# A change to a kernel

A Trainium2 kernel in raw Bass. Each change is traced through the code before it is run; then its result is given, and at the end why.

## The inputs

The reference program's inputs, by name, type and shape:

~~~text
L0_attn_z: float32 [4, 1024, 128]
L0_attn_ln_scale: float32 [128]
L0_attn_ln_bias: float32 [128]
L0_attn_w_qkv: float32 [128, 384]
L0_attn_w_proj: float32 [128, 128]
L0_attn_b_proj: float32 [128]
L0_ffn_W_r: float32 [128, 128]
L0_ffn_W_k: float32 [128, 128]
L0_ffn_W_v: float32 [128, 128]
L0_ffn_mu_r: float32 [128]
L0_ffn_mu_k: float32 [128]
L1_attn_W_attn: float32 [128, 384]
L1_attn_W_proj: float32 [128, 128]
L1_ffn_Wg: float32 [8, 128]
L1_ffn_W1: float32 [8, 128, 512]
L1_ffn_b1: float32 [8, 512]
L1_ffn_W2: float32 [8, 512, 128]
L1_ffn_b2: float32 [8, 128]
~~~

## The kernel

This version passes the check below. Parts that the changes do not touch are left out, as marked.

~~~python
import concourse.bass as bass
from concourse import mybir
from contextlib import ExitStack
F32 = mybir.dt.float32
BF16 = mybir.dt.bfloat16
I32 = mybir.dt.int32
ALU = mybir.AluOpType
ACT = mybir.ActivationFunctionType
AX = mybir.AxisListType
P = 128
B, T, D, H, HD = 4, 1024, 128, 16, 8
NT = B * T // P
# ... lines 13 to 16 left out
ROWS = NPART * NPART * HD
KROWS = 96
XROWS = ROWS + NPART
HQ = 4
QUADS = B * H // HQ
LM = 64
PAIRS = H // 2
NPAIR = B * PAIRS
E, TOPK = 8, 2
CAP = int(round(TOPK * B * T * 1.05 / E))
ENTRIES = TOPK * B * T
# ... lines 28 to 32 left out
BANK = 512
class Link:
    def __init__(self, eng, sem, turn=None, per=0, start=0):
        self.eng, self.sem, self.turn, self.per, self.n = eng, sem, turn, per, start
    def __call__(self, ins):
        self.n += 1
        ins.then_inc(self.sem, 1)
        self.eng.wait_ge(self.sem, self.n if self.turn is None else self.turn * self.per + self.n)
    def end(self):
        assert self.n == self.per, self.n
def at(turn, per, k):
    return turn * per + k
def over_last(ap, n):
    return ap.unsqueeze(2).broadcast_to([ap.shape[0], ap.shape[1], n])
class Program:
    pass
def make(nc, ctx, ins):
# ... lines 50 to 53 left out
    g.sb = lambda name, shape, dt=F32: ctx.enter_context(nc.sbuf_tensor(name, shape, dt))
    sems = {}
    def sem(name):
        if name not in sems:
            sems[name] = nc.alloc_semaphore(name=name)
        return sems[name]
# ... lines 60 to 67 left out
    g.sem, g.clear, g.release = sem, clear, release
    g.dram = lambda name, shape, dt=F32: nc.dram_tensor(name, shape, dt, kind="Internal").ap()
    g.ps = ctx.enter_context(nc.psum_tensor("psum", [P, 8 * BANK], F32))
    g.bank = lambda k, n=1: g.ps[:, k * BANK:(k + n) * BANK]
    g.X = g.sb("x_res", [P, NT, D])
# ... lines 73 to 75 left out
    g.ident = g.sb("ident", [P, P])
# ... lines 77 to 85 left out
    g.cols = g.sb("cols", [P, 8])
# ... lines 87 to 90 left out
    g.q_ops = g.dram("q_ops", [QUADS, HQ, NPART, HD, T], BF16)
    g.k_ops = g.dram("k_ops", [QUADS, HQ, 2 * NPART - 1, HD, T], BF16)
    g.v_ops = g.dram("v_ops", [QUADS, P, HQ, TB * 2 * HD])
    g.av_out = g.dram("av_out", [QUADS, HQ, 2 * HD, T])
# ... lines 95 to 99 left out
def rows_times(nc, dst, lhs, rhs):
    n = rhs.shape[1]
    for t in range(TB):
        last = nc.tensor.matmul(dst[:, t * n:(t + 1) * n], lhs[:, t * P:(t + 1) * P], rhs, start=True, stop=True)
    return last
def wide(nc, dst, lhs, rhs):
    for j in range(T // BANK):
        last = nc.tensor.matmul(dst[:, j * BANK:(j + 1) * BANK], lhs, rhs[:, j * BANK:(j + 1) * BANK],
                                start=True, stop=True)
    return last
def fold(link, nc, tmp, dst, src, op):
    n = src.shape[1]
    link(nc.gpsimd.tensor_tensor(tmp[:, 0:n, 0:4], src[:, :, 0:4], src[:, :, 4:8], op))
# ... lines 113 to 118 stand in the diff
SLOTS = 3
DUOS = 2 * QUADS
MROWS = 64
MAXES = 2 * TB
ITEMS = MAXES + 1
LATE = 2
T_GROUP = 5
LEAD = ITEMS + LATE - 2 * T_GROUP
EARLY = 1
RECS = B - 1
# ... lines 129 to 135 left out
def project(g, dst, oT, which=range(TB)):
    for t in which:
        last = g.nc.tensor.matmul(dst[:, t * P:(t + 1) * P], oT[:, t * P:(t + 1) * P], g.wproj0[:, :],
                                  start=True, stop=True)
    return last
def layer0_inputs(g):
    nc, sem = g.nc, g.sem
# ... lines 143 to 153 left out
        sb = lambda name, shape, dt=F32: mem.enter_context(nc.sbuf_tensor(name, shape, dt))
# ... lines 155 to 173 left out
    with nc.Block() as block:
        @block.vector
        def _(dve):
            def stats(b):
                dve.wait_ge(sem(f"a_x{b}"), 16)
                for t in range(TB):
                    nc.vector.bn_stats(st[:, b, t, :], g.X[:, b * TB + t, :]).then_inc(sem("a_stats"), 1)
# ... lines 181 to 184 left out
                nc.vector.tensor_scalar(v8[:, b, :], mv[:, b, :, 1], EPS, None, ALU.add).then_inc(sem("a_var"), 1)
            def xn(b):
                dve.wait_ge(sem("a_rstd"), b + 1)
                for t in range(TB):
                    nc.vector.tensor_scalar(g.XN[:, b * TB + t, :], g.X[:, b * TB + t, :], mv[:, b, t, 0:1],
                                            rstd[:, b, t:t + 1], ALU.subtract, ALU.mult).then_inc(sem("a_xn"), 1)
# ... lines 191 to 208 left out
            def first_maximum(n):
                dve.wait_ge(sem("b_max_scores"), n + 1)
                pair = g.bank(2 * (n % 2), 2).rearrange("p (h x) -> p h x", h=2)
                nc.vector.reduce_max(g.mx[:, 0, :, n // 2, n % 2], pair, AX.X).then_inc(sem("b_max_done"), 1)
            nc.vector.memset(xnT[:, 0:1], 0.0).then_inc(sem("a_const"), 1)
            dve.wait_ge(sem("masks_set"), 1)
            link = Link(dve, sem("dve_step"))
# ... lines 216 to 232 left out
            nc.vector.tensor_copy(g.b1T[:, :], g.bank(5)[:, 0:E * HC]).then_inc(sem("w_ready"), 1)
# ... lines 234 to 261 left out
            for c in range(SLOTS):
                nc.vector.memset(g.v0[c][:, HQ * P:], 0.0).then_inc(sem("b_rows_set"), 1)
        @block.gpsimd
        def _(pool):
            link = Link(pool, sem("pool_step"))
            link(nc.gpsimd.memset(g.ident[:, :], 0.0))
            nc.gpsimd.affine_select(out=g.ident[:, :], in_=g.ident[:, :], compare_op=ALU.not_equal, fill=1.0,
                                    base=0, pattern=[[-1, P]], channel_multiplier=1).then_inc(sem("ident_set"), 1)
            link(nc.gpsimd.memset(g.headmask[:, :], float(LM) / T))
            link(nc.gpsimd.affine_select(out=g.headmask[:, :], in_=g.headmask[:, :], compare_op=ALU.is_ge,
                                         fill=0.0, base=0, pattern=[[-HD, H]], channel_multiplier=1))
            link(nc.gpsimd.affine_select(out=g.headmask[:, :], in_=g.headmask[:, :], compare_op=ALU.is_ge,
                                         fill=0.0, base=HD - 1, pattern=[[HD, H]], channel_multiplier=-1))
            nc.gpsimd.memset(g.eps_pow[:, :], -0.5).then_inc(sem("masks_set"), 1)
            g.pool_steps = link.n
            nc.gpsimd.memset(vs[:, :, :, HD:2 * HD], 1.0).then_inc(sem("a_const"), 1)
            pool.wait_ge(sem("a_const"), 2)
            link = Link(pool, sem("a_r28_step"))
# ... lines 280 to 294 left out
        def _(act):
            def keep_xnT(b):
                act.wait_ge(sem("a_xT_ps"), b + 1)
                act.activation(xnT[:, 1:T + 1], D0, ACT.Copy).then_inc(sem("a_xnT"), 1)
# ... lines 299 to 305 left out
            for b in range(B):
                for j, src in enumerate((D2, D3)):
# ... lines 308 to 310 left out
                    act.activation(part[j][0][:, :], src, ACT.Copy).then_inc(sem("a_part1"), 1)
# ... lines 312 to 314 left out
                act.activation(vs[:, :, :, 0:HD].rearrange("p h n d -> p n h d"),
                               D0.rearrange("p (n h d) -> p n h d", h=H, d=HD), ACT.Copy).then_inc(sem("a_vs"), 1)
# ... lines 317 to 320 left out
                for j in range(2):
# ... lines 322 to 324 left out
                    act.activation(part[j][1][:, :], res[j][:, :], ACT.Copy).then_inc(sem("a_part2"), 1)
# ... lines 326 to 337 left out
        def _(pe):
# ... lines 339 to 367 left out
            for b in range(B):
# ... lines 369 to 384 left out
                for t in range(TB):
                    dst = D1[:, t * P:(t + 1) * P]
# ... lines 387 to 404 left out
        def _(sp):
            xin = g.x_in.rearrange("b (n p) d -> p (b n) d", p=P)
            def load_x(b):
                sp.dma_start(g.X[:, b * TB:(b + 1) * TB, :], xin[:, b * TB:(b + 1) * TB, :]).then_inc(sem(f"a_x{b}"), 16)
# ... lines 409 to 447 left out
def load_quad(g, sp, quad, c):
    def moved(dst, src):
        sp.dma_start(dst, src).then_inc(g.sem(f"b_loaded{c}"), 16)
# ... lines 451 to 473 left out
def layer0_attention(g):
    nc, sem = g.nc, g.sem
    with ExitStack() as mem:
        sb = lambda name, shape, dt=F32: mem.enter_context(nc.sbuf_tensor(name, shape, dt))
# ... lines 478 to 485 left out
        den = sb("d_den", [P, T])
# ... lines 487 to 492 left out
    S = g.bank(0, 2)
# ... lines 494 to 496 left out
    through = lambda kb: 2 * (kb + 1) + (kb >= T_GROUP)
    upto = lambda d, kb: min(len(seq), ITEMS * (d + 1) - 1 + LEAD + through(kb))
    with nc.Block() as block:
        @block.vector
        def _(dve):
            def item(n):
                d, i = seq[n]
                dve.wait_ge(sem("b_max_scores"), n + 1)
                if i is not None:
                    pair = g.bank(2 * (n % 2), 2).rearrange("p (h x) -> p h x", h=2)
                    nc.vector.reduce_max(mx[:, d % 2, :, i // 2, i % 2], pair, AX.X).then_inc(sem("b_max_done"), 1)
                    if i == MAXES - 1:
                        dve.wait_ge(sem("b_max_done"), n + 1)
                        nc.vector.reduce_max(m[:, d % 2, :], mx[:, d % 2, :, :, :].rearrange("p h t a -> p (h t) a"),
                                             AX.X).then_inc(sem("b_m"), 1)
# ... lines 512 to 521 left out
            for d in range(DUOS):
# ... lines 523 to 525 left out
                if 0 <= b < RECS and d % 8 == 3:
                    dve.wait_ge(sem("d_dens"), 16 * (b + 1))
                    nc.vector.reciprocal(dens[:, b, :], dens[:, b, :]).then_inc(sem("d_recs"), 1)
                if 0 <= b < EARLY and d % 8 == 7:
                    dve.wait_ge(sem("d_loaded"), 32 * (b + 1))
                    nc.vector.tensor_tensor(oT[:, b, :], num[:, :], den[:, :], ALU.mult).then_inc(sem("d_oT"), 1)
            link = Link(dve, sem("d_step"))
            for b in range(EARLY):
                mine = slice(b * TB, (b + 1) * TB)
                dve.wait_ge(sem("d_s"), len(PROJECT_AT) * (b + 1))
                dve.wait_ge(sem("d_biased"), b + 1)
                nc.vector.tensor_tensor(t1[:, :, :], tiles(S), g.XN[:, mine, :], ALU.add).then_inc(sem("d_t1"), 1)
# ... lines 538 to 545 left out
                nc.vector.tensor_scalar(v8, ss8, 1.0 / D, EPS, ALU.mult, ALU.add).then_inc(sem("d_var"), 1)
# ... lines 547 to 549 left out
        def _(act):
            def evacuate(d):
# ... lines 552 to 554 left out
                act.activation(acc[:, d % 2, :], AV, ACT.Copy).then_inc(sem("b_acc"), 1)
# ... lines 556 to 567 left out
        def _(pe):
# ... lines 569 to 592 left out
            def project_piece(piece):
# ... lines 594 to 597 left out
                project(g, S, oT[:, 0, :], range(piece * n, (piece + 1) * n)).then_inc(sem("d_s"), 1)
# ... lines 599 to 601 left out
            for d in range(DUOS):
                s, p = d // 2 % SLOTS, d % 2
                pe.wait_ge(sem("b_m_loaded"), 16 * NPART * (d + 1))
                for kb in range(TB):
                    if d == DUOS - 1 and kb in PROJECT_AT:
                        project_piece(PROJECT_AT.index(kb))
                    for i in range(4):
                        n, h, half = 4 * (TB * d + kb) + i, 2 * p + i // 2, i % 2
# ... lines 610 to 620 left out
        def _(pool):
# ... lines 622 to 628 left out
            def load_sums(b):
                for s in range(2):
                    pool.wait_ge(sem(f"b_stored{s}"), 16 * 4 * 4 * (b + 1))
                src = g.av_out[b * 4:b * 4 + 4, :, HD, :].rearrange("q h (c t) -> (q h) c t", t=P)
                pool.dma_start(dens[:, b, :], src).then_inc(sem("d_dens"), 16)
# ... lines 634 to 637 left out
            def load_values(b):
                pool.wait_ge(sem("d_recs_kept"), 16 * (b + 1))
                if b < EARLY:
                    if b:
                        pool.wait_ge(sem("d_oT"), b)
                    src = g.av_out[b * 4:b * 4 + 4, :, 0:HD, :].rearrange("q h d t -> (q h) d t")
                    pool.dma_start(num[:, :], src).then_inc(sem("d_loaded"), 16)
                    src = g.recs[b:b + 1, :, :].rearrange("a h t -> (a h) t").unsqueeze(1).broadcast_to([H, HD, T])
                    pool.dma_start(den[:, :], src).then_inc(sem("d_loaded"), 16)
# ... lines 647 to 665 left out
        def _(sp):
            def store_maxima(d):
                for i in range(NPART):
# ... lines 669 to 672 left out
                    dst = q[d // 2 % SLOTS][ROWS + i:ROWS + i + 1, 2 * (d % 2):2 * (d % 2) + 2, :]
                    sp.dma_start(dst.rearrange("r h (t x) -> r (h t) x", x=P), neg[:, i, :])\
                      .then_inc(sem("b_m_loaded"), 16)
            def store_values(d):
                sp.wait_ge(sem("b_acc"), d + 1)
                for i in range(4):
                    dst = g.av_out[d // 2, 2 * (d % 2) + i // 2, :, i % 2 * BANK:(i % 2 + 1) * BANK]
                    sp.dma_start(dst, acc[32 * i:32 * i + 2 * HD, d % 2, :]).then_inc(sem(f"b_stored{d % 2}"), 16)
# ... lines 681 to 711 left out
VL = D + E
def layer0_outputs(g):
    nc, sem = g.nc, g.sem
    g.LG = g.sb("logits", [P, NT, E])
    g.KS = g.sb("k_softmax", [P, NPAIR, LM])
    g.NV = g.sb("nv", [P, NPAIR, HD])
# ... lines 718 to 721 left out
    g.oh = g.sb("r_onehot", [P, TOPK, NT, E])
# ... lines 723 to 725 left out
    g.upper = g.sb("r_upper", [P, P])
    g.ones = g.sb("r_ones", [P, P])
    g.iint = g.sb("r_iota_int", [P, E + TOPK * NT], I32)
    g.iof = g.sb("r_iota", [P, E + TOPK * NT])
    with ExitStack() as mem:
        sb = lambda name, shape, dt=F32: mem.enter_context(nc.sbuf_tensor(name, shape, dt))
        dens = sb("c_dens", [P, P])
        num = sb("c_num", [P, T])
        den = sb("c_den", [P, T])
# ... lines 735 to 746 left out
        kx = sb("c_kx", [P, HQ, 2, LM])
# ... lines 748 to 760 left out
    NVT = lambda r: D0[:, BANK + r * P:BANK + (r + 1) * P]
    vl_at = lambda t: slice((1 + t // 3) * BANK + t % 3 * VL, (1 + t // 3) * BANK + (t % 3 + 1) * VL)
    strip = lambda p: slice(32 * (p // 2), 32 * (p // 2) + 32)
    landmarks = lambda p: qlm[strip(p), 2 * (p % 2):2 * (p % 2) + 2, :].rearrange("p h n -> p (h n)")
    place = lambda p: next(2 * c + pair.index(p) for c, pair in enumerate(COUPLES) if p in pair)
    mine = lambda n: slice(n * TB, (n + 1) * TB)
    with nc.Block() as block:
        @block.vector
        def _(dve):
            def router(part):
                link = Link(dve, sem("dve_step"), start=g.dve_steps)
                iota8 = g.iof[:, 0:E].unsqueeze(1).broadcast_to([P, NT, E])
                spread = lambda ap: over_last(ap, E)
                gates, gx, oh, idx, rsum = g.gates, g.gx, g.oh, g.idx, g.rsum
# ... lines 775 to 798 left out
            front = Link(dve, sem("c_norm"))
            def norm(n, part):
                done = n - EARLY + 1
                if part == 0:
                    dve.wait_ge(sem("c_s"), done)
                    nc.vector.tensor_tensor(t1[:, :, :], tiles(D3), g.XN[:, mine(n), :], ALU.add).then_inc(sem("c_t1"), 1)
# ... lines 805 to 813 left out
                if part == 3:
                    front(nc.vector.reduce_sum(ss8, t1[:, :, :], AX.X))
                    nc.vector.tensor_scalar(v8, ss8, 1.0 / D, EPS, ALU.mult, ALU.add).then_inc(sem("c_var"), 1)
# ... lines 817 to 819 left out
            def k_softmax(b):
                link = Link(dve, sem("c_k_step"), b, 1)
                dve.wait_ge(sem("c_ke"), b + 1)
                link(nc.vector.reduce_sum(ksum, ke[:, :, :], AX.X))
                nc.vector.reciprocal(krec, ksum).then_inc(sem("c_krec"), 1)
# ... lines 825 to 827 left out
            def batch(b):
# ... lines 829 to 839 left out
                for c in range(NC):
                    for s in range(2):
                        p = COUPLES[c][s]
                        dve.wait_ge(sem("c_n_ps"), PAIRS * b + 2 * c + s + 1)
                        nc.vector.reduce_max(nm[:, p:p + 1], (D1, D2)[s], AX.X, negate=True).then_inc(sem("c_nm"), 1)
# ... lines 845 to 849 left out
                    if b == 0 and c == 0:
                        dve.wait_ge(sem("c_dens"), 16)
                        nc.vector.reciprocal(dens[:, :], dens[:, :]).then_inc(sem("c_recs"), 1)
                dve.wait_ge(sem("c_K_ps"), b + 1)
                kmx4 = kmx.rearrange("p (j r) -> p j r", r=2)
                nc.vector.reduce_max(kmx4, KPS, AX.X).then_inc(sem("c_kmx"), 1)
                dve.wait_ge(sem("c_kmx"), b + 1)
                nc.vector.tensor_tensor(kx[:, :, :, :], KPS, kmx4.unsqueeze(3).broadcast_to([P, HQ, 2, LM]),
                                        ALU.subtract).then_inc(sem("c_kx"), 1)
                dve.wait_ge(sem("c_en"), PAIRS * (b + 1))
                nc.vector.reciprocal(nrec[:, :], nden[:, :]).then_inc(sem("c_nrec"), 1)
# ... lines 861 to 865 left out
                for r in range(2):
                    for i in range(2):
                        half = slice(LM * i, LM * i + LM)
                        src = NVT(r)[half, :].rearrange("p (j c) -> p j c", j=4)
                        c = (2 * r + i) * HD
                        dst = g.NV[half, b * PAIRS:(b + 1) * PAIRS, :].rearrange("p (j r) d -> p j r d", r=2)
                        by = nrec[half, :].rearrange("p (j r) -> p j r", r=2)[:, :, r]
                        nc.vector.tensor_tensor(dst[:, :, r, :], src[:, :, c:c + HD],
                                                by.unsqueeze(2).broadcast_to([LM, 4, HD]), ALU.mult)\
# ... lines 875 to 881 left out
        def _(pool):
            def outputs_of(n):
                dst = n - EARLY
                pool.wait_ge(sem("c_av"), 32 * (dst + 1))
                if dst >= 1:
                    pool.wait_ge(sem("c_s"), dst)
                nc.gpsimd.tensor_tensor(oT[:, :], num[:, :], den[:, :], ALU.mult).then_inc(sem("c_oT"), 1)
            g.clear(pool, "a_")
            outputs_of(EARLY)
            link = Link(pool, sem("pool_step"), start=g.pool_steps)
# ... lines 892 to 898 stand in the diff
            for b in range(B):
                pool.wait_ge(sem("c_v"), 2 * (b + 1))
                nc.gpsimd.tensor_copy(g.LG[:, mine(b), :], vl[:, :, D:VL]).then_inc(sem("c_lg_kept"), 1)
                if b + 1 < B:
                    if b + 2 < B:
                        outputs_of(b + 2)
                    pool.wait_ge(sem("c_var"), b + 1)
# ... lines 906 to 908 left out
        def _(act):
            def batch(b):
                act.wait_ge(sem("c_xT_ps"), b + 1)
                act.activation(xT[:, :], D2, ACT.Copy).then_inc(sem("c_xT"), 1)
                act.wait_ge(sem("c_k_ps"), b + 1)
                act.activation(kT[:, :], D1, ACT.Copy).then_inc(sem("c_kT"), 1)
# ... lines 915 to 917 left out
                act.activation(qT[:, :], D2, ACT.Copy).then_inc(sem("c_qT"), 1)
# ... lines 919 to 921 left out
                for lo, hi in ((0, 6), (6, TB)):
                    k, n = 1 + lo // 3, min(3, hi - lo)
                    src = g.bank(k, -(-(hi - lo) // 3)).rearrange("p (i x) -> p i x", x=BANK)[:, :, 0:n * VL]
                    act.activation(vl[:, lo:hi, :].rearrange("p (i n) c -> p i (n c)", n=n), src, ACT.Copy)\
                       .then_inc(sem("c_v"), 1)
                def transposed_out(c, s):
# ... lines 928 to 930 left out
                    act.activation(enT[:, :, p * P:(p + 1) * P], tiles((D0, D3)[s]), ACT.Copy).then_inc(sem("c_enT"), 1)
# ... lines 932 to 946 left out
                act.wait_ge(sem("c_kx"), b + 1)
# ... lines 948 to 954 left out
        def _(pe):
            def x_transposed(b):
                if b >= EARLY:
                    pe.wait_ge(sem("c_xn"), b - EARLY + 1)
                if b >= 1:
                    pe.wait_ge(sem("c_kx"), b)
# ... lines 961 to 963 left out
            def batch(b):
# ... lines 965 to 1023 left out
                for r in range(2):
                    for j in range(4):
                        p = 2 * j + r
                        last = nc.tensor.matmul(KPS[:, j, r, :], landmarks(p), kl[strip(p), :], start=True, stop=True)
# ... lines 1028 to 1034 left out
                last.then_inc(sem("c_nv"), 1)
                if b + 1 < B:
                    x_transposed(b + 1)
                pe.wait_ge(sem("c_nvT"), b + 1)
                for r in range(2):
                    last = nc.tensor.transpose(NVT(r), nvT[:, 2 * r:2 * r + 2, :].rearrange("p i n -> p (i n)"),
                                               g.ident[:, :])
                last.then_inc(sem("c_nv_ps"), 1)
# ... lines 1043 to 1048 stand in the diff
                src = g.av_out[n * 4:n * 4 + 4, :, 0:HD, :].rearrange("q h d t -> (q h) d t")
                sp.dma_start(num[:, :], src).then_inc(sem("c_av"), 16)
                src = g.recs[n:n + 1, :, :].rearrange("a h t -> (a h) t").unsqueeze(1).broadcast_to([H, HD, T])
                sp.dma_start(den[:, :], src).then_inc(sem("c_av"), 16)
            load(EARLY)
            src = g.av_out[RECS * 4:B * 4, :, HD, :].rearrange("q h (c t) -> (q h) c t", t=P)
            sp.dma_start(dens[:, :], src).then_inc(sem("c_dens"), 16)
            for b in range(B):
# ... lines 1057 to 1068 left out
STEPS = 4
TURNS = NT // STEPS
SPAN = STEPS * P
# ... lines 1072 to 1074 left out
def mark_entries(g, link, k):
    link(g.nc.gpsimd.tensor_scalar(g.XNW[:, :, D:D + 1], g.iof[:, E + k * NT:E + (k + 1) * NT].unsqueeze(2),
                                   float(1 - E * CAP), None, ALU.add))
    link(g.nc.gpsimd.tensor_copy(g.XNW[:, :, D + 1:D + 2], g.CW[:, k, :].unsqueeze(2)))
def dispatch(g, pool, n):
    pool.indirect_dma_start(g.x_disp[:, :], bass.IndirectOffsetOnAxis(g.rows_out[:, n:n + 1], 0),
                            g.XNW[:, n % NT, :], None).then_inc(g.sem("dispatched"), 16)
def inverse_and_routing(g):
    nc, sem = g.nc, g.sem
    g.WM = g.sb("w_landmark", [P, NPAIR, 32])
    g.ROW = g.sb("row_taken", [P, TOPK * NT], I32)
    g.rows_out = g.sb("row_sent", [P, TOPK * NT], I32)
    g.qs = g.sb("f_q", [P, 2, SPAN])
# ... lines 1088 to 1122 stand in the diff
                link(nc.gpsimd.tensor_tensor(tot[:, c, s:, :], tot[:, a, s:, :], tot[:, a, :TOPK * NT - s, :], ALU.add))
                link(nc.gpsimd.tensor_copy(tot[:, c, :s, :], tot[:, a, :s, :]))
                a, c, s = c, a, 2 * s
            link(nc.gpsimd.tensor_tensor(tot[:, a, :, :], tot[:, a, :, :], tot[:, 0, :, :], ALU.subtract))
            link(nc.gpsimd.tensor_tensor(tot[:, c, :, :], tot[:, 3, :, :], tot[:, a, :, :], ALU.add))
            link(nc.gpsimd.tensor_tensor(tot[:, c, :, :], tot[:, c, :, :],
                                         g.oh[:, :, :, :].rearrange("p k n e -> p (k n) e"), ALU.mult))
            cnt, within, start, dump, w1, w2 = (e64[:, i, :] for i in range(6))
            flat = lambda ap: ap.rearrange("p k n -> p (k n)")
            fold(link, nc, g.fold, cnt, tot[:, c, :, :], ALU.add)
            link(nc.gpsimd.tensor_scalar(within, cnt, float(CAP), None, ALU.is_lt))
            link(nc.gpsimd.tensor_tensor(flat(g.CW[:, :, :]), flat(g.CW[:, :, :]), within, ALU.mult))
            link(nc.gpsimd.tensor_scalar(start, flat(g.idx[:, :, :]), float(E), float(CAP), ALU.add, ALU.mult))
            link(nc.gpsimd.tensor_tensor(w1, start, cnt, ALU.add))
            link(nc.gpsimd.tensor_tensor(w1, w1, g.iof[:, E:], ALU.subtract))
            link(nc.gpsimd.tensor_tensor(w1, w1, within, ALU.mult))
            link(nc.gpsimd.tensor_tensor(w1, w1, g.iof[:, E:], ALU.add))
            link(nc.gpsimd.tensor_copy(g.rows_out[:, :], w1))
# ... lines 1141 to 1149 stand in the diff
        @block.vector
        def _(dve):
            def landmarks(b):
# ... lines 1153 to 1279 stand in the diff
                load_queries(g, sp, k)
def load_rows(g, sp, e):
    c, first, sem = e % 2, e * CAP, g.sem(f"e_x_loaded{e % 2}")
    sp.dma_start(g.xe[c][:, 0:XT - 1, :],
                 g.x_disp[first:first + (XT - 1) * P, :].rearrange("(t p) d -> p t d", p=P)).then_inc(sem, 16)
    sp.dma_start(g.xe[c][0:LASTROWS, XT - 1, :], g.x_disp[first + (XT - 1) * P:first + CAP, :]).then_inc(sem, 16)
def load_expert(g, sp, e):
    c, sem = e % 2, g.sem(f"e_w_loaded{e % 2}")
    sp.dma_start(g.w1[c][:, :], g.W1[e, :, :]).then_inc(sem, 16)
    sp.dma_start(g.w2[c][:, :, :], g.W2[e, :, :].rearrange("(c p) d -> p c d", p=P)).then_inc(sem, 16)
    sp.dma_start(g.b2c[c][:, :], g.b2[e:e + 1, :].broadcast_to([P, D])).then_inc(sem, 16)
def layer1_attention(g):
    nc, sem = g.nc, g.sem
# ... lines 1293 to 1296 left out
    with ExitStack() as mem:
        sb = lambda name, shape, dt=F32: mem.enter_context(nc.sbuf_tensor(name, shape, dt))
        mh = sb("f_max", [P, 2, HQ, HQ])
        lx = sb("f_lx", [P, 2, HQ, HQ, LM])
# ... lines 1301 to 1306 left out
    qs, klm, sums, spread = g.qs, g.klm, g.sums, g.spread
# ... lines 1308 to 1310 left out
    with nc.Block() as block:
        @block.gpsimd
        def _(pool):
            for c in range(2):
                nc.gpsimd.memset(g.xe[c][:, XT - 1, :], 0.0).then_inc(sem("e_set"), 1)
            mark_entries(g, Link(pool, sem("pool_step"), start=g.pool_steps), 1)
# ... lines 1317 to 1321 left out
        def _(sp):
            for c in range(2):
                load_expert(g, sp, c)
            for k in range(2, TURNS):
                sp.wait_ge(sem("f_scores"), STEPS * (k - 1))
# ... lines 1327 to 1332 left out
        def _(dve):
            def reciprocals(k):
                dve.wait_ge(sem("f_den"), k + 1)
                nc.vector.reciprocal(rec[:, :], DEN[k][:, 0:P]).then_inc(sem("f_rec"), 1)
# ... lines 1337 to 1341 left out
            for n in range(NT):
                dve.wait_ge(sem("f_scores"), n + 1)
                nc.vector.reduce_max(mh[:, n % 2, :, :], SC, AX.X).then_inc(sem("f_max"), 1)
# ... lines 1345 to 1360 left out
        def _(act):
# ... lines 1362 to 1368 left out
            def spread_out(k):
# ... lines 1370 to 1372 left out
                act.activation(recs[:, :], WIDE[k], ACT.Copy).then_inc(sem("f_recs"), 1)
# ... lines 1374 to 1394 left out
        def _(pe):
# ... lines 1396 to 1413 left out
            def numerators(k):
                pe.wait_ge(sem("f_lT"), STEPS * (k + 1))
                if 1 <= k < TURNS - 1:
                    pe.wait_ge(sem("f_yT"), k)
                for r in range(2):
                    for j in range(4):
                        nc.tensor.matmul(NUM[k][32 * j:32 * j + 32, :], g.WM[:, (k // 2) * PAIRS + 2 * j + r, :],
                                         lT[:, k % 2, 2 * j + r, :], start=(r == 0), stop=(r == 1))
            def denominators(k, which=range(STEPS)):
                if 1 <= k < TURNS - 1:
                    pe.wait_ge(sem("f_out"), k)
                for s in which:
                    pe.wait_ge(sem("f_lT"), STEPS * k + s + 1)
                    for r in range(2):
                        for j in range(4):
                            last = nc.tensor.matmul(DEN[k][32 * j:32 * j + 32, 0:P], sums[:, s, r, :],
                                                    lT[:, k % 2, 2 * j + r, s * P:(s + 1) * P],
                                                    start=(s == 0 and r == 0), stop=(s == STEPS - 1 and r == 1))
                    if s == STEPS - 1:
                        last.then_inc(sem("f_den"), 1)
            def spread_wide(k):
                pe.wait_ge(sem("f_rec"), k + 1)
                for s in range(STEPS):
                    last = nc.tensor.matmul(WIDE[k][:, s * P:(s + 1) * P], spread[:, s, :], rec[:, :], start=True, stop=True)
                last.then_inc(sem("f_spread_ps"), 1)
            def outputs(k):
                pe.wait_ge(sem("f_yT"), k + 1)
                for s in range(STEPS):
                    last = nc.tensor.matmul(OUT[k][:, s * P:(s + 1) * P], yT[:, k % 2, s * P:(s + 1) * P], g.wproj1[:, :],
                                            start=True, stop=True)
                last.then_inc(sem("f_s"), 1)
            stages = ((numerators, NUM_AT), (denominators, DEN_AT), (spread_wide, SPREAD_AT), (outputs, OUT_AT))
            pe.wait_ge(sem("f_klm"), B)
            pe.wait_ge(sem("f_sums"), 1 + 8 * STEPS)
            pe.wait_ge(sem("f_spread"), 1 + STEPS)
            for n in range(NT):
                scores(n)
                for stage, turn in stages:
                    k, s = (n - turn) // STEPS - 1, (n - turn) % STEPS
                    if s == 0 and k >= 0:
                        stage(k)
                if n >= 1:
                    transposed(n - 1)
            pe.wait_ge(sem("f_lx"), 2 * NT)
            denominators(TURNS - 1, range(STEPS - 1))
            transposed(NT - 1)
            spread_wide(TURNS - 2)
            denominators(TURNS - 1, range(STEPS - 1, STEPS))
# ... lines 1462 to 1469 left out
def experts(g):
    nc, sem = g.nc, g.sem
    with ExitStack() as mem:
        sb = lambda name, shape, dt=F32: mem.enter_context(nc.sbuf_tensor(name, shape, dt))
# ... lines 1474 to 1496 left out
    with nc.Block() as block:
# ... lines 1498 to 1507 left out
        def _(pool):
            nc.gpsimd.tensor_scalar(unused[:, :, :], g.iof[:, E:E + 2 * XT].rearrange("p (c t) -> p c t", c=2),
                                    float(ENTRIES + 1 - E * CAP), None, ALU.add).then_inc(sem("e_unused"), 1)
# ... lines 1511 to 1647 left out
def combine(g):
    nc, sem = g.nc, g.sem
    with ExitStack() as mem:
        sb = lambda name, shape, dt=F32: mem.enter_context(nc.sbuf_tensor(name, shape, dt))
# ... lines 1652 to 1656 left out
    with nc.Block() as block:
        @block.vector
        def _(dve):
            def finish(i):
# ... lines 1661 to 1664 left out
                nc.vector.tensor_tensor(g.X[:, s, :], g.X[:, s, :], sg[:, s, :], ALU.add).then_inc(sem("g_x"), 1)
            for i in range(PARTS):
                s = part(i)
                dve.wait_ge(sem(f"g_loaded{i}"), 16 * TOPK)
                nc.vector.tensor_tensor(f[:, s, :], yk[:, 0, s, :], yk[:, 1, s, :], ALU.add).then_inc(sem("g_f"), 1)
# ... lines 1670 to 1680 left out
        def _(sp):
            src = g.y_tok[0:ENTRIES, :].rearrange("(k n p) d -> p k n d", p=P, k=TOPK)
            dst = g.out.rearrange("b (n p) d -> p (b n) d", p=P)
            for i in range(PARTS):
                s = part(i)
                for k in range(TOPK):
                    sp.dma_start(yk[:, k, s, :], src[:, k, s, :]).then_inc(sem(f"g_loaded{i}"), 16)
            for i in range(PARTS):
                s = part(i)
                sp.wait_ge(sem("g_x"), i + 1)
                sp.dma_start(dst[:, s, :], g.X[:, s, :]).then_inc(sem("out_stored"), 16)
# ... lines 1692 to 1725 left out
~~~

## The check

Each version is built for the chip and then run in the instruction-level simulator with its race detector on. The run must end, and the outputs must be finite and agree with the reference within bounds. A version can fail by a data race, a semaphore race, a deadlock, NaN or inf, wrong values, a read of memory that it has not written, or a refusal by the build. The simulator fills memory that was never written with NaN and refuses most reads of bytes that still belong to an earlier tile. The race detector takes semaphore waits and drains, with what follows from them, as order. Queue order serves between TensorE's matmuls and transposes, except in the row-tile case below; on another engine it does not order a compute instruction's write after an earlier compute instruction's read, whatever the distance. It also counts as data races, when nothing orders them, two engines on one PSUM bank and 32-partition quadrant, reads included; two matmuls from different row tiles of one tiling mode into one bank and quadrant; and two Pool instructions in which different Q7 cores both read or both write the same 16 partitions, the cores being counted from each operand's start partition. A wait on an engine's compute instruction covers its earlier compute instructions. Most reads of SBUF or PSUM bytes last written under another tensor's name are refused, padding included.

## Change 1, to the kernel above

~~~diff
--- before.py
+++ after.py
@@ -113,6 +113,7 @@
     link(nc.gpsimd.tensor_tensor(tmp[:, 0:n, 4:6], tmp[:, 0:n, 0:2], tmp[:, 0:n, 2:4], op))
     link(nc.gpsimd.tensor_tensor(dst.unsqueeze(2), tmp[:, 0:n, 4:5], tmp[:, 0:n, 5:6], op))
 ITERS = 6
+COUNTS = 2
 AHEAD = 12
 GR = 8
 NG = NPAIR // GR
@@ -892,7 +893,7 @@
             link(nc.gpsimd.memset(g.upper[:, :], 1.0))
             link(nc.gpsimd.affine_select(out=g.upper[:, :], in_=g.upper[:, :], compare_op=ALU.is_gt, fill=0.0,
                                          base=0, pattern=[[1, P]], channel_multiplier=-1))
-            nc.gpsimd.memset(g.ones[:, :], 1.0)
+            link(nc.gpsimd.memset(g.ones[:, :], 1.0))
             nc.gpsimd.iota(g.iint[:, 0:E], pattern=[[1, E]], base=-E, channel_multiplier=0)
             link(nc.gpsimd.iota(g.iint[:, E:], pattern=[[P, TOPK * NT]], base=E * CAP, channel_multiplier=1))
             nc.gpsimd.tensor_copy(g.iof[:, :], g.iint[:, :]).then_inc(sem("r_iota"), 1)
@@ -1043,6 +1044,10 @@
             x_transposed(0)
             for b in range(B):
                 batch(b)
+            chosen = g.oh[:, :, :, :].rearrange("p k n e -> p (k n e)")
+            pe.wait_ge(sem("c_kx"), B)
+            nc.tensor.matmul(g.bank(COUNTS), g.upper[:, :], chosen, start=True, stop=True).then_inc(sem("r_counts"), 1)
+            nc.tensor.matmul(g.bank(COUNTS + 1), g.ones[:, :], chosen, start=True, stop=True).then_inc(sem("r_counts"), 1)
         @block.sync
         def _(sp):
             def load(n):
@@ -1088,35 +1093,34 @@
     g.klm = g.sb("f_klm", [P, B, HQ, LM])
     g.sums = g.sb("f_sums", [P, STEPS, 2, 32])
     g.spread = g.sb("f_spread", [P, STEPS, P])
+    ZW = LM + HD
     with ExitStack() as mem:
         sb = lambda name, shape, dt=F32: mem.enter_context(nc.sbuf_tensor(name, shape, dt))
-        X = sb("i_x", [P, NPAIR, LM])
-        AQ = sb("i_aq", [P, NPAIR, P])
+        AZ = sb("i_az", [P, NPAIR, ZW])
+        V = sb("i_v", [P, NPAIR, ZW])
+        W = sb("i_w", [P, NPAIR, ZW])
+        S = sb("i_s", [P, NPAIR, LM])
         twin = sb("i_ones", [P, P])
-        eyes = sb("i_eyes", [P, 4, LM])
         den = sb("i_den", [P, NPAIR])
         z = sb("i_z", [P, NPAIR, HD])
         tot = sb("r_tot", [P, 4, TOPK * NT, E])
         e64 = sb("r_e64", [P, 6, TOPK * NT])
-    MM, XS, AC = 3 * NG, 3 * NG, NG
+    PR = 2 * NG
     grp = lambda ap, n: ap[:, n * GR:(n + 1) * GR, :]
     squares = lambda k: g.bank(k).rearrange("p (n c) -> p n c", c=LM)
-    both_banks = lambda n: g.bank(2 * n, 2).rearrange("p (n c) -> p n c", c=P)
-    eye = lambda i: eyes[:, i, :].unsqueeze(1).broadcast_to([P, GR, LM])
+    pairs_of = lambda n: g.bank(2 * n, 2).rearrange("p (n c) -> p n c", c=P)
     halves = [slice(LM * i, LM * i + LM) for i in range(2)]
     narrow = lambda k: g.bank(k)[:, 0:GR * HD].rearrange("p (n d) -> p n d", d=HD)
+    def landmark_block(eng_op, n, i, name):
+        w = narrow(2 * n + 1).rearrange("p (j r) d -> p j r d", r=2)
+        wm = grp(g.WM, n).rearrange("p (j r) c -> p j r c", r=2)
+        for r in range(2):
+            c = 16 * r + HD * i
+            eng_op(wm[halves[i], :, r, c:c + HD], w[halves[i], :, r, :]).then_inc(g.sem(name), 1)
     with nc.Block() as block:
         @block.gpsimd
         def _(pool):
             link = Link(pool, sem("pool_step"), start=g.pool_steps)
-            nc.gpsimd.memset(g.WM[:, :, :], 0.0).then_inc(sem("i_wm"), 1)
-            nc.gpsimd.memset(g.spread[:, :, :], 0.0).then_inc(sem("f_spread"), 1)
-            pool.wait_ge(sem("f_spread"), 1)
-            for s in range(STEPS):
-                to = g.spread[:, s, :].rearrange("p (j h d) -> p j h d", j=4, h=HQ)
-                nc.gpsimd.affine_select(out=to, in_=to, compare_op=ALU.not_equal, fill=1.0, base=-HQ * s,
-                                        pattern=[[-32, 4], [-1, HQ], [0, HD]], channel_multiplier=1)\
-                  .then_inc(sem("f_spread"), 1)
             pool.wait_ge(sem("r_counted"), 3)
             a, c, s = 1, 2, 1
             while s < TOPK * NT:
@@ -1141,9 +1145,24 @@
             link(nc.gpsimd.tensor_scalar(w2, cnt, float(CAP - 1), None, ALU.min))
             link(nc.gpsimd.tensor_tensor(w2, w2, start, ALU.add))
             link(nc.gpsimd.tensor_copy(g.ROW[:, :], w2))
+            nc.gpsimd.memset(g.WM[:, :, :], 0.0).then_inc(sem("i_wm_clear"), 1)
+            nc.gpsimd.memset(g.spread[:, :, :], 0.0).then_inc(sem("f_spread"), 1)
+            nc.gpsimd.memset(g.sums[:, :, :, :], 0.0).then_inc(sem("f_sums"), 1)
+            pool.wait_ge(sem("f_spread"), 1)
+            for s in range(STEPS):
+                to = g.spread[:, s, :].rearrange("p (j h d) -> p j h d", j=4, h=HQ)
+                nc.gpsimd.affine_select(out=to, in_=to, compare_op=ALU.not_equal, fill=1.0, base=-HQ * s,
+                                        pattern=[[-32, 4], [-1, HQ], [0, HD]], channel_multiplier=1)\
+                  .then_inc(sem("f_spread"), 1)
+            pool.wait_ge(sem("f_sums"), 1)
+            for i, half in enumerate(halves):
+                to = g.sums[half, :, :, :].rearrange("p s r (t c) -> p (s r) t c", t=2)
+                nc.gpsimd.affine_select(out=to, in_=to, compare_op=ALU.not_equal, fill=1.0, base=-i,
+                                        pattern=[[-2, 2 * STEPS], [0, 2], [1, 16]], channel_multiplier=0)\
+                  .then_inc(sem("f_sums"), 1)
             mark_entries(g, link, 0)
             for t in range(NT):
-                pool.wait_ge(sem("i_mm"), AHEAD + t * (MM * ITERS - AHEAD) // NT)
+                pool.wait_ge(sem("i_mm"), AHEAD + t * (PR * (ITERS - 1) - AHEAD) // NT)
                 dispatch(g, pool, t)
             pool.wait_ge(sem("dispatched"), 16 * NT)
             g.pool_steps = link.n
@@ -1153,127 +1172,113 @@
                 nc.vector.scalar_tensor_tensor(g.klm[:, b, :, :], g.KL[:, b, :].unsqueeze(1).broadcast_to([P, HQ, LM]),
                                                float(LM) / T, over_last(g.mask4[:, :], LM), ALU.mult, ALU.mult)\
                   .then_inc(sem("f_klm"), 1)
-            def ones_of(s):
-                for r in range(2):
-                    for i in range(2):
-                        row = HQ * s + 2 * r + i
-                        for c in (row, 16 + row):
-                            nc.vector.memset(g.sums[LM * i:LM * i + LM, s, r, c:c + 1], 1.0).then_inc(sem("f_sums"), 1)
-            nc.vector.memset(g.sums[:, :, :, :], 0.0).then_inc(sem("f_sums"), 1)
+            def difference(it, n, cols):
+                dve.wait_ge(sem("i_mm"), at(it, PR, n + 1))
+                nc.vector.scalar_tensor_tensor(grp(V, n)[:, :, cols], grp(AZ, n)[:, :, cols], 7.0,
+                                               pairs_of(n)[:, :, cols], ALU.mult, ALU.subtract).then_inc(sem("i_v"), 1)
+            def rest(it, n, cols):
+                dve.wait_ge(sem("i_w"), at(it, NG, n + 1))
+                nc.vector.scalar_tensor_tensor(grp(W, n)[:, :, cols], grp(AZ, n)[:, :, cols], 3.25,
+                                               grp(W, n)[:, :, cols], ALU.mult, ALU.add).then_inc(sem("i_rest"), 1)
+            def advance(it, n, dst, cols):
+                dve.wait_ge(sem("i_rest"), at(it, NG, n + 1))
+                dve.wait_ge(sem("i_mm"), at(it, PR, NG + n + 1))
+                nc.vector.tensor_tensor(dst, pairs_of(n)[:, :, cols], grp(W, n)[:, :, cols], ALU.add)\
+                  .then_inc(sem("i_az"), 1)
             nc.vector.memset(twin[:, :], 0.0).then_inc(sem("i_twin"), 1)
             dve.wait_ge(sem("i_twin"), 1)
-            dve.wait_ge(sem("f_sums"), 1)
             for half in halves:
                 nc.vector.memset(twin[half, half], 1.0).then_inc(sem("i_twin"), 1)
-            for i, f in enumerate((7.0, 15.0, 13.0, 1.0)):
-                for half in halves:
-                    nc.vector.tensor_scalar(eyes[half, i, :], g.ident[half, half], f, None, ALU.mult)\
-                      .then_inc(sem("i_eyes"), 1)
-            link = Link(dve, sem("dve_step"), start=g.dve_steps)
-            dve.wait_ge(sem("i_eyes"), 8)
-            dve.wait_ge(sem("i_colsum"), 1)
-            link(nc.vector.reduce_max(den[:, :], g.bank(0, 4).rearrange("p (n c) -> p n c", c=LM), AX.X))
-            nc.vector.reciprocal(den[:, :], den[:, :]).then_inc(sem("i_den"), 1)
-            dve.wait_ge(sem("i_den"), 1)
-            nc.vector.tensor_tensor(AQ[:, :, LM:P], eyes[:, 3, :].unsqueeze(1).broadcast_to([P, NPAIR, LM]),
-                                    over_last(den[:, :], LM), ALU.mult).then_inc(sem("i_den"), 1)
+            for b in range(B):
+                landmarks(b)
+            for n in range(NG):
+                mine = slice(n * GR, (n + 1) * GR)
+                dve.wait_ge(sem("i_colsum"), n + 1)
+                nc.vector.reduce_max(den[:, mine], squares(n), AX.X).then_inc(sem("i_den"), 1)
+                dve.wait_ge(sem("i_den"), 2 * n + 1)
+                nc.vector.reciprocal(den[:, mine], den[:, mine]).then_inc(sem("i_den"), 1)
+            dve.wait_ge(sem("i_den"), 2 * NG)
+            nc.vector.tensor_tensor(AZ[:, :, LM:ZW], g.NV[:, :, :], over_last(den[:, :], HD), ALU.mult)\
+              .then_inc(sem("i_az"), 1)
             for n in range(NG):
                 dve.wait_ge(sem("i_gram"), n + 1)
-                nc.vector.tensor_tensor(grp(AQ, n)[:, :, 0:LM], squares(2 * n), over_last(den[:, n * GR:(n + 1) * GR], LM),
-                                        ALU.mult).then_inc(sem("i_a"), 1)
-                dve.wait_ge(sem("i_a"), n + 1)
-                nc.vector.scalar_tensor_tensor(grp(X, n), grp(AQ, n)[:, :, 0:LM], -1.0, eye(0), ALU.mult, ALU.add)\
-                  .then_inc(sem("i_x"), 1)
-            g.dve_steps = link.n
-            for it in range(0, ITERS):
-                for stage in range(2):
-                    for n in range(NG):
-                        dve.wait_ge(sem("i_mm"), at(it, MM, stage * NG + n + 1))
-                        nc.vector.scalar_tensor_tensor(grp(X, n), squares(2 * n + stage), -1.0, eye(1 + stage),
-                                                       ALU.mult, ALU.add).then_inc(sem("i_x"), 1)
-                    if it < B:
-                        (landmarks, ones_of)[stage](it)
-                for n in range(NG if it + 1 < ITERS else 0):
-                    dve.wait_ge(sem("i_aq"), at(it, AC, n + 1))
-                    nc.vector.scalar_tensor_tensor(grp(X, n), grp(AQ, n)[:, :, 0:LM], -1.0, eye(0), ALU.mult, ALU.add)\
-                      .then_inc(sem("i_x"), 1)
+                nc.vector.tensor_tensor(grp(AZ, n)[:, :, 0:LM], squares(4 + n), over_last(den[:, n * GR:(n + 1) * GR], LM),
+                                        ALU.mult).then_inc(sem("i_az"), 1)
+            for it in range(ITERS):
+                last = it + 1 == ITERS
+                cols = slice(LM if last else 0, ZW)
+                dst = lambda n: grp(z, n) if last else grp(AZ, n)
+                difference(it, 0, cols)
+                difference(it, 1, cols)
+                rest(it, 0, cols)
+                difference(it, 2, cols)
+                rest(it, 1, cols)
+                difference(it, 3, cols)
+                advance(it, 0, dst(0), cols)
+                rest(it, 2, cols)
+                advance(it, 1, dst(1), cols)
+                rest(it, 3, cols)
+                advance(it, 2, dst(2), cols)
+                advance(it, 3, dst(3), cols)
+            dve.wait_ge(sem("i_wm_clear"), 1)
+            for n in range(NG):
+                dve.wait_ge(sem("i_landmark"), n + 1)
+                landmark_block(nc.vector.tensor_copy, n, 1, "i_wm_low")
         @block.scalar
         def _(act):
-            act.wait_ge(sem("r_counts"), 2)
-            for i, k in ((0, 6), (1, 6), (3, 7)):
+            for i, k in ((0, COUNTS + 1), (1, COUNTS + 1), (3, COUNTS)):
                 act.activation(tot[:, i, :, :], g.bank(k).rearrange("p (n e) -> p n e", e=E), ACT.Copy)\
                    .then_inc(sem("r_counted"), 1)
             for n in range(NG):
                 act.wait_ge(sem("i_kt_ps"), n + 1)
-                act.activation(grp(X, n), squares(4 + n % 2), ACT.Copy).then_inc(sem("i_kt"), 1)
-            for it in range(0, ITERS):
+                act.activation(grp(S, n), squares(4 + n), ACT.Copy).then_inc(sem("i_kt"), 1)
+            for it in range(ITERS):
+                cols = slice(LM if it + 1 == ITERS else 0, ZW)
                 for n in range(NG):
-                    act.wait_ge(sem("i_mm"), at(it, MM, 2 * NG + n + 1))
-                    if it + 1 < ITERS:
-                        act.activation(grp(AQ, n), both_banks(n), ACT.Copy, scale=0.25).then_inc(sem("i_aq"), 1)
-                    else:
-                        act.activation(grp(AQ, n)[:, :, LM:P], both_banks(n)[:, :, LM:P], ACT.Copy, scale=0.25)\
-                           .then_inc(sem("i_aq"), 1)
+                    act.wait_ge(sem("i_mm"), at(it, PR, n + 1))
+                    act.activation(grp(S, n), pairs_of(n)[:, :, 0:LM], ACT.Copy, scale=0.25).then_inc(sem("i_s"), 1)
+                    act.activation(grp(W, n)[:, :, cols], pairs_of(n)[:, :, cols], ACT.Copy, scale=-3.75)\
+                       .then_inc(sem("i_w"), 1)
+            act.wait_ge(sem("i_wm_clear"), 1)
             for n in range(NG):
-                act.wait_ge(sem("i_z"), n + 1)
-                act.activation(grp(z, n), narrow(2 * n), ACT.Copy).then_inc(sem("i_z_out"), 1)
-            act.wait_ge(sem("i_wm"), 1)
-            for n in range(NG):
-                act.wait_ge(sem("i_w"), n + 1)
-                w = narrow(2 * n + 1).rearrange("p (j r) d -> p j r d", r=2)
-                wm = grp(g.WM, n).rearrange("p (j r) c -> p j r c", r=2)
-                for r in range(2):
-                    for i, half in enumerate(halves):
-                        c = 16 * r + HD * i
-                        act.activation(wm[half, :, r, c:c + HD], w[half, :, r, :], ACT.Copy).then_inc(sem("i_wm"), 1)
+                act.wait_ge(sem("i_landmark"), n + 1)
+                landmark_block(lambda out, src: act.activation(out, src, ACT.Copy), n, 0, "i_wm_high")
         @block.tensor
         def _(pe):
-            def squared(n, out, lhs, rhs, name):
+            def products(n, out, lhs, rhs, name):
                 for i in range(GR):
                     for half in halves:
                         last = nc.tensor.matmul(out[half, i, :], lhs(n * GR + i, half), rhs(n * GR + i, half),
                                                 start=True, stop=True)
                 last.then_inc(sem(name), 1)
-            x_of = lambda p, half: X[half, p, :]
-            a_of = lambda p, half: AQ[half, p, 0:LM]
-            aq_of = lambda p, half: AQ[half, p, :]
-            q_of = lambda p, half: AQ[half, p, LM:P]
-            both = g.oh[:, :, :, :].rearrange("p k n e -> p (k n e)")
-            nc.tensor.matmul(g.bank(7), g.upper[:, :], both, start=True, stop=True).then_inc(sem("r_counts"), 1)
-            nc.tensor.matmul(g.bank(6), g.ones[:, :], both, start=True, stop=True).then_inc(sem("r_counts"), 1)
+            k_of = lambda p, half: g.KS[half, p, :]
+            s_of = lambda p, half: S[half, p, :]
+            for n in range(NG):
+                products(n, squares(4 + n), k_of, lambda p, half: g.ident[half, half], "i_kt_ps")
             pe.wait_ge(sem("i_twin"), 3)
-            for j in range(4):
-                last = nc.tensor.matmul(g.bank(j), twin[:, :], g.KS[:, 8 * j:8 * j + 8, :].rearrange("p n c -> p (n c)"),
-                                        start=True, stop=True)
-            last.then_inc(sem("i_colsum"), 1)
             for n in range(NG):
-                if n >= 2:
-                    pe.wait_ge(sem("i_kt"), n - 1)
-                squared(n, squares(4 + n % 2), lambda p, half: g.KS[half, p, :], lambda p, half: g.ident[half, half],
-                        "i_kt_ps")
-            pe.wait_ge(sem("i_den"), 1)
+                if n == COUNTS:
+                    pe.wait_ge(sem("r_counted"), 3)
+                nc.tensor.matmul(g.bank(n), twin[:, :], grp(g.KS, n).rearrange("p n c -> p (n c)"), start=True, stop=True)\
+                  .then_inc(sem("i_colsum"), 1)
             pe.wait_ge(sem("i_kt"), NG)
-            pe.wait_ge(sem("r_counted"), 3)
             for n in range(NG):
-                squared(n, squares(2 * n), x_of, x_of, "i_gram")
-            pe.wait_ge(sem("i_den"), 2)
+                products(n, squares(4 + n), s_of, s_of, "i_gram")
             for it in range(ITERS):
-                for stage in range(2):
-                    for n in range(NG):
-                        pe.wait_ge(sem("i_x"), at(it, XS, stage * NG + n + 1))
-                        squared(n, squares(2 * n + stage), a_of, x_of, "i_mm")
+                last = it + 1 == ITERS
+                cols = slice(LM if last else 0, ZW)
                 for n in range(NG):
-                    pe.wait_ge(sem("i_x"), at(it, XS, 2 * NG + n + 1))
-                    if it + 1 < ITERS:
-                        squared(n, both_banks(n), x_of, aq_of, "i_mm")
-                    else:
-                        squared(n, both_banks(n)[:, :, LM:P], x_of, q_of, "i_mm")
+                    pe.wait_ge(sem("i_az"), 1 + NG * it + (n + 1 if it else (NG if n > 1 else 2 * n + 2)))
+                    products(n, pairs_of(n)[:, :, 0:ZW], lambda p, half: AZ[half, p, 0:LM],
+                             lambda p, half: AZ[half, p, :], "i_mm")
+                for n in range(NG):
+                    pe.wait_ge(sem("i_v"), at(it, NG, n + 1))
+                    pe.wait_ge(sem("i_s"), at(it, NG, n + 1))
+                    pe.wait_ge(sem("i_w"), at(it, NG, n + 1))
+                    products(n, pairs_of(n)[:, :, cols], s_of, lambda p, half: V[half, p, cols], "i_mm")
             for n in range(NG):
-                pe.wait_ge(sem("i_aq"), at(ITERS - 1, AC, n + 1))
-                squared(n, narrow(2 * n), q_of, lambda p, half: g.NV[half, p, :], "i_z")
-            for n in range(NG):
-                pe.wait_ge(sem("i_z_out"), n + 1)
-                squared(n, narrow(2 * n + 1), lambda p, half: g.KS[half, p, :], lambda p, half: z[half, p, :], "i_w")
+                pe.wait_ge(sem("i_az"), 1 + NG * ITERS + n + 1)
+                products(n, narrow(2 * n + 1), k_of, lambda p, half: z[half, p, :], "i_landmark")
         @block.sync
         def _(sp):
             for k in range(2):
~~~

### Trace

1. The hunks, in order.
- `COUNTS = 2`: names the PSUM bank for the routing counts.
- `g.ones` memset: now goes through `link` (`pool_step`).
- `layer0_outputs`, PE: the two count matmuls move here, into banks 2 and 3, after `c_kx` reaches B. They increment `r_counts`.
- `inverse_and_routing` buffers: X, AQ and eyes go. AZ, V and W ([P,32,72]) and S ([P,32,64]) come.
- Pool: the memsets of WM, spread and sums and their selects now follow the routing. `f_sums` is incremented here.
- Dispatch pacing: uses `PR`.
- DVE: `ones_of`, `eyes` and the old iteration go. `difference`, `rest` and `advance` come.
- ACT: the `r_counts` wait goes. ACT now makes S and W from PSUM.
- PE: two product phases per iteration, then the landmark products.

2. Constants. NPAIR = 4·8 = 32, GR = 8, so NG = 4, PR = 8 and ITERS = 6. `pairs_of(n)` is banks 2n and 2n+1, 128 columns per pair, of which 72 are used. Four pairs fill a bank, so no matmul crosses one. A half has K = 64 and writes its own 64 partitions, so the two row tiles touch different quadrants of a bank. That closes the row-tile question.

3. Algebra. P = A[A|Z], V = 7[A|Z] − P, S = 0.25A², W = −3.75P + 3.25[A|Z], and the new value is S·V + W. This equals A(13 − 15A + 7A² − A³)/4 applied to [A|Z], which is the old 7, 15, 13 recurrence. Using A as `lhsT` needs A symmetric. It starts as a Gram matrix scaled by a constant per half, so it is. Z starts as NV/den, matching Q = I/den followed by Q·NV. Values are not the concern.

4. `i_az` counts: 1 for Z, 4 for A, then 4 per iteration.
- it = 0: PE waits 3, 5, 5, 5. The A part of group 0 is the 2nd increment and of group 1 the 3rd, so both are covered. Banks 4 to 7 are rewritten only after all four Gram reads (5).
- it = 1: PE waits 6+n, and `advance(0,n)` gives 5+n+1 = 6+n.
- Landmark: PE waits 26+n, and `advance(5,n)` gives 5+20+n+1 = 26+n.
These waits are satisfiable and exact.

5. Do S, V and W get rewritten too early? `difference(it+1,n)` and the ACT copies wait for phase 1 of it+1. That product is issued after phase 2 of the previous iteration, and a wait on it covers the earlier PE instructions. W of the next iteration also follows `advance`, through `i_az`. `advance` writes AZ after `i_rest` and after `i_mm`, so its earlier DVE and PE readers are done.

6. Who reads P in PSUM after phase 1? DVE: `dve.wait_ge(sem("i_mm"), at(it, PR, n + 1))`, then `scalar_tensor_tensor` with `pairs_of(n)[:, :, cols]`. ACT: `act.wait_ge(sem("i_mm"), at(it, PR, n + 1))`, then `activation(grp(S, n), pairs_of(n)[:, :, 0:LM]...)` and the W copy from the same banks. At it = 0, n = 0 both wait for `i_mm` ≥ 1, and both then read banks 0 and 1 on all four quadrants.

7. Does another line order those two reads? ACT's loop has no wait on `i_v`. `difference(0,0)` has no wait on `i_s` or `i_w`. The earliest DVE wait on ACT is in `rest(it,0)`, after `difference` 0 and 1. PE's waits on `i_v`, `i_s` and `i_w` order only the later phase 2 write after both readers. The pair stays unordered, as do groups 1 (banks 2, 3), 2 and 3. In the middle trip it = 3, both wait for 24+n+1. In the last, it = 5, DVE reads columns 64 to 71 while ACT reads 0 to 63 and then 64 to 71, still in the same banks.

8. Does it matter that both are reads? The Trainium skill's PSUM page says a ScalarE read together with a VectorE read on one bank and quadrant raises the collision error, even at disjoint columns. The check counts reads as well. This is a finding: an unordered bank conflict.

9. Landmark copies: ACT takes half 0 and DVE half 1 of bank 2n+1. These are different quadrants, so there is no conflict. Each waits for `i_landmark` and `i_wm_clear`.

10. `f_sums`: the old increments were 1 + 4·8 = 33. The new ones are 1 for the memset and 2 for the selects, so 3. The pattern places ones where column = i + 2(2s + r), repeated at +16, which matches the old rows. But layer 1's PE keeps `pe.wait_ge(sem("f_sums"), 1 + 8 * STEPS)`, which is 33, and no hunk changes it. On the printed lines that wait is never met: a second fault, a hang. `f_spread` still gives 1 + 4.

11. Count matmuls: banks 2 and 3 are rewritten by `colsum` only after `r_counted` ≥ 3, via `if n == COUNTS`. ACT reads bank 3 twice and bank 2 once, and no other engine touches them in that interval. The removed `r_counts` wait relies on the boundary between blocks. The router's writes to `g.oh` and the layout of KPS stand in lines left out.

12. Space: removed 8192 + 16384 + 1024 = 25600 bytes, added 3·9216 + 8192 = 35840, so 10240 more per partition. The total cannot be formed from the printed lines.

13. Weighing. The DVE and ACT reads of step 6 occur in the first trip of the inverse, with no ordering on any schedule. The `f_sums` hang comes only in the next block, after 6 iterations. The bank conflict is met first, so a data race is forecast, with the hang as the runner-up should races be reported only after the run.

Verdict before the run: it fails with a data race (chance of passing: 2 in 100).

### Result

The version failed with a data race.

~~~text
PsumBankConflict: PSUM bank conflict (core 0): Activation READ(psum) and the earlier DVE READ(psum) both use PSUM bank 0, partitions 0-31, and nothing orders them: the earlier instruction is DVE instruction #961 and engine Activation is only synchronized with DVE instructions through #958.
Prior Instruction I-12747 : DVE TensorScalarPtr wait:S[i_mm]>=1 out=[dt.float32@i_v_set:[[2304, 128], [1, 576]]] in=[dt.float32@i_az_set:[[2304, 128], [1, 576]], 7, dt.float32@psum_set:[[4096, 128], [128, 8], [1, 72]]] op0=AluOpType.mult reverse0=False op1=AluOpType.subtract reverse1=False apply_transpose=False is_tensor_scalar_addr=False is_scalar_tensor_tensor=True is_tensor_tensor_scan=False negate_second_output=False  update:S[i_v]++1
Current Instruction I-12941 : ACT Activation wait:S[i_mm]>=1 out=[dt.float32@i_s_set:[[2048, 128], [1, 512]]] in=[dt.float32@psum_set:[[4096, 128], [128, 8], [1, 64]], 0, 0.25, 0] func=ActivationFunctionType.Copy  update:S[i_s]++1
~~~

## Trying a fix

Steps 6 and 7 found it: DVE #961 (`i_v`) and the ACT copy (`i_s`) both read bank 0 once `i_mm` reaches 1. ACT must also wait for `i_v`. Step 10's `f_sums` count is mended too, with waits around the half-partition Pool selects.

~~~diff
--- before.py
+++ after.py
@@ -1156,4 +1156,5 @@
                   .then_inc(sem("f_spread"), 1)
             pool.wait_ge(sem("f_sums"), 1)
+            pool.wait_ge(sem("f_spread"), 1 + STEPS)
             for i, half in enumerate(halves):
                 to = g.sums[half, :, :, :].rearrange("p s r (t c) -> p (s r) t c", t=2)
@@ -1161,4 +1162,5 @@
                                         pattern=[[-2, 2 * STEPS], [0, 2], [1, 16]], channel_multiplier=0)\
                   .then_inc(sem("f_sums"), 1)
+            pool.wait_ge(sem("f_sums"), 3)
             mark_entries(g, link, 0)
             for t in range(NT):
@@ -1237,4 +1239,5 @@
                 for n in range(NG):
                     act.wait_ge(sem("i_mm"), at(it, PR, n + 1))
+                    act.wait_ge(sem("i_v"), at(it, NG, n + 1))
                     act.activation(grp(S, n), pairs_of(n)[:, :, 0:LM], ACT.Copy, scale=0.25).then_inc(sem("i_s"), 1)
                     act.activation(grp(W, n)[:, :, cols], pairs_of(n)[:, :, cols], ACT.Copy, scale=-3.75)\
@@ -1450,5 +1453,5 @@
             stages = ((numerators, NUM_AT), (denominators, DEN_AT), (spread_wide, SPREAD_AT), (outputs, OUT_AT))
             pe.wait_ge(sem("f_klm"), B)
-            pe.wait_ge(sem("f_sums"), 1 + 8 * STEPS)
+            pe.wait_ge(sem("f_sums"), 3)
             pe.wait_ge(sem("f_spread"), 1 + STEPS)
             for n in range(NT):
~~~

ACT now follows `difference` in each group, and `rest` n-2 is all that DVE needs before `difference` n, so no cycle forms. The select on partitions 64 to 127 starts at core 0, so the Pool waits part it from the full-width instructions before and after. The `f_sums` total is 3, which layer 1 now awaits. The risk left is values, or a fault in left-out lines after the inverse. Chance of passing: 84 in 100.

The patched version passed the check.

The run confirms the patched version as a whole; it was not run on a chip. The `i_v` wait cures the race and gives up the overlap of the DVE and ACT reads of one group. DVE waiting for `i_w` ahead of `difference` would be another place. "all that DVE needs" is too strong: `difference` also waits for `i_mm`, and in a later iteration follows the earlier `advance` calls. No run tested the `f_sums` and Pool hunks alone.

## Why change 1 failed

The deciding rule is in the check's own text, "reads included", and in the Trainium skill's PSUM page: a ScalarE read with a VectorE read on one bank and quadrant raises `PSUM_COLLISION` and mostly returns wrong data. Before the change each product had one reading engine: DVE read the first two stages, ACT the third, and PE's waits stood between. A chip would be harmed whenever the two reads overlap; not run there.

The trace in hindsight. The forecast was right. Steps 6 to 8 decided it.

Two statements are false, though the verdict rests on neither. Step 4 calls the `i_az` waits exact, which holds only from it = 1 on. At it = 0 the products of groups 0, 1 and 2 need 2, 3 and 4 increments and wait for 3, 5 and 5, which is more than needed and harmless. Step 3 has a factor A too many. S·V + W equals (13 − 15A + 7A² − A³)/4 applied to [A|Z], which is what the old recurrence applied to [A|Q].

Step 10's second fault is mended in the patched version, whose layer 1 waits for 3. The run stopped at the race, so the hang was not run, but the arithmetic stands.

The trace did not examine the order between the Pool selects. The one on `g.sums[half, ...]` for the second half starts at partition 64, so its cores are counted from there, while a full-width instruction gives partitions 64 to 79 to core 4. The wait for `f_sums` ≥ 1 covers the memsets but not the `g.spread` selects issued after them, and nothing parted the last select from `mark_entries`. By the check's rule that is a third fault; no message speaks to it, and the patched version adds the waits.

Step 11 rested on left-out lines for `g.oh` and KPS; step 12 could form no space total. The patched version leaves both places unchanged, which settles them for the check.

To carry over. When a change lets VectorE and ScalarE both read one PSUM bank in the same 32-partition quadrant, look for a wait that orders the two reads with each other, not only with the matmul. When increments of a semaphore are regrouped, recount every wait on it, including those in later blocks. When work on half the partitions moves to Pool, recount which cores serve them.
